# A change to a kernel

A Trainium2 kernel in Tile for eight cores. Each change is traced through the code before it is run; then its result is given, and at the end why.

## The inputs

From the reference program:

~~~python
kernel_name = 'mk_hybrid_d1_jaxref_r8_0c09b9'
~~~

The reference program's inputs, by name, type and shape, before any split over the cores:

~~~text
L0_attn_a_x: bfloat16 [8, 512, 128]
L0_attn_a_w_attn: bfloat16 [384, 128]
L0_attn_a_w_proj: bfloat16 [128, 128]
L0_attn_b_A_log: bfloat16 [128, 16]
L0_attn_b_D: bfloat16 [128]
L0_attn_b_dt_proj_w: bfloat16 [128, 64]
L0_attn_b_dt_proj_b: bfloat16 [128]
L0_attn_b_x_proj_w: bfloat16 [64, 128]
L0_attn_b_B_proj_w: bfloat16 [16, 128]
L0_attn_b_C_proj_w: bfloat16 [16, 128]
L0_ffn_Wg: bfloat16 [128, 8]
L0_ffn_W1: bfloat16 [8, 128, 256]
L0_ffn_W2: bfloat16 [8, 128, 256]
L0_ffn_W3: bfloat16 [8, 256, 128]
~~~

## The kernel

This version passes the check below. Lines that stand in the diff are not repeated here, as marked.

~~~python
import numpy as np
import ml_dtypes
import concourse.bass as bass
from concourse import mybir
F32, BF, F16, I32 = mybir.dt.float32, mybir.dt.bfloat16, mybir.dt.float16, mybir.dt.int32
A = mybir.AluOpType
AF = mybir.ActivationFunctionType
X = mybir.AxisListType.X
T, D, NH, HD, E, H, NS, R = 512, 128, 16, 8, 8, 256, 16, 64
NEG = -1e30
HT = 256
def input_shard_spec():
    return {"L0_attn_a_x": (("core_a", "core_b", "hbm"), None, None)}
def _consts():
    inv = (1.0 / np.float32(10000.0) ** (np.arange(0, HD, 2, dtype=np.float32) / HD)).astype(np.float32)
    fr = np.outer(np.arange(T, dtype=np.float32), inv).astype(np.float32).astype(np.float64)
    row = np.arange(128) % HD
    cos = np.cos(fr)[:, row % 4].T
    sin = (np.sin(fr)[:, row % 4] * np.where(row < 4, 1.0, -1.0)[None, :]).T
    eye = np.eye(128)
    f = np.concatenate([eye, eye - 1.0 / 128, cos, sin], 1).astype(np.float32)
    r = np.arange(64)[:, None]
    j = np.arange(64)[None, :]
# ... lines 24 to 30 stand in the diff
            for jj in range(4):
                for s in slots:
                    for d in range(8):
# ... lines 34 to 40 stand in the diff
    V, S, G, PE = nc.vector, nc.scalar, nc.gpsimd, nc.tensor
    f_np, mk_np, h_np = _consts()
    f_d = nc.inline_tensor(f_np, name="cst_f32")
    mk_d = nc.inline_tensor(mk_np, name="cst_mask")
    h_d = nc.inline_tensor(h_np, name="cst_f16")
    out = outs[0]
    wp = tc.alloc_tile_pool(name="w", bufs=1)
    kp = tc.alloc_tile_pool(name="k", bufs=2)
    ps = tc.alloc_tile_pool(name="ps", bufs=8, space=bass.MemoryType.PSUM)
    sml = lambda: ps.tile([128, 512], F32, name="sml", tag="sml")
    S.preload_act_table_set("exp_and_others")
    xin = wp.tile([128, 2, 2, 128], BF, name="xin")
    nc.sync.dma_start(out=xin[:], in_=ins["L0_attn_a_x"].rearrange("o (h p c) d -> p (o h) c d", p=128, c=2))
# ... lines 54 to 68 stand in the diff
    wg_b = wp.tile([128, E], BF, name="wg_b")
    nc.scalar.dma_start(out=wg_b[:], in_=ins["L0_ffn_Wg"][:, :])
    w1 = wp.tile([128, E, H], BF, name="w1")
    w2 = wp.tile([128, E, H], BF, name="w2")
    w3 = wp.tile([128, E, 2, D], BF, name="w3")
    sraw = wp.tile([128, 4, 128], BF, name="sraw")
    nc.gpsimd.dma_start(out=sraw[:, 0, 0:R], in_=ins["L0_attn_b_dt_proj_w"][:, :])
    nc.gpsimd.dma_start(out=sraw[0:R, 1, :], in_=ins["L0_attn_b_x_proj_w"][:, :])
    nc.gpsimd.dma_start(out=sraw[0:NS, 2, :], in_=ins["L0_attn_b_B_proj_w"][:, :])
    nc.gpsimd.dma_start(out=sraw[0:NS, 3, :], in_=ins["L0_attn_b_C_proj_w"][:, :])
    colb = wp.tile([128, 2], BF, name="colb")
    nc.gpsimd.dma_start(out=colb[:, 0:1], in_=ins["L0_attn_b_D"].rearrange("(p o) -> p o", o=1))
    nc.gpsimd.dma_start(out=colb[:, 1:2], in_=ins["L0_attn_b_dt_proj_b"].rearrange("(p o) -> p o", o=1))
    alog = wp.tile([128, NS], BF, name="alog")
    nc.gpsimd.dma_start(out=alog[:], in_=ins["L0_attn_b_A_log"][:, :])
    nc.gpsimd.dma_start(out=w1[:], in_=ins["L0_ffn_W1"].rearrange("e d h -> d e h"))
    nc.gpsimd.dma_start(out=w2[:], in_=ins["L0_ffn_W2"].rearrange("e d h -> d e h"))
    nc.gpsimd.dma_start(out=w3[:], in_=ins["L0_ffn_W3"].rearrange("e (t p) d -> p e t d", p=128))
    warm = wp.tile([128, 512], BF, name="warm")
    V.memset(warm[:], 0.0)
    xa = wp.tile([128, 2, 64 + T], F16, name="xa")
    Kst = wp.tile([128, 4, 64 + T], F16, name="Kst")
    Qst = wp.tile([128, 4, T], F16, name="Qst")
    Vw = wp.tile([128, 8, NH, 17], F16, name="Vw")
    G.memset(xa[:, :, 0:64], 0.0)
    G.memset(Kst[:, :, 0:64], 0.0)
    G.memset(Vw[:, :, :, 16:17], 1.0)
    wT = wp.tile([128, 5, 128], BF, name="wT")
    wpT = wp.tile([128, 128], F32, name="wpT")
    identE = wp.tile([128, 128, E], F16, name="identE")
    x1 = wp.tile([128, 2, 2, 128], F32, name="x1")
    x2 = wp.tile([128, 2, 2, 128], F32, name="x2")
    x3 = wp.tile([128, 2, 2, 128], F32, name="x3")
    mine = wp.tile([128, 2, 256], BF, name="mine")
    nat = lambda ap: ap.rearrange("p (c t) -> p t c", c=2)
    tok2 = lambda ap: ap.rearrange("p (t c) -> p t c", c=2)
    cd = lambda ap: ap.rearrange("p (c d) -> p c d", c=2)
    def rsqrt(eng, q, var, rs):
# ... lines 107 to 113 stand in the diff
        eng.scalar_tensor_tensor(out=y1, in0=b, scalar=-2.38924456, in1=y0, op0=A.add, op1=A.mult)
# ... lines 115 to 121 stand in the diff
        rs = wp.tile([128, n], F32, name=f"rs{name}")
        for c in range(n):
# ... lines 124 to 130 stand in the diff
                        op0=A.subtract, op1=A.mult)
    def weave(main, side, per=1):
        for _ in main:
            for _ in range(per):
                if side is not None and next(side, 0) == 0:
                    side = None
        if side is not None:
            for _ in side:
                pass
    def warmup(n):
        w = sml()
# ... lines 142 to 156 stand in the diff
        for c in range(2):
            center(xn, xin[:, h], mv, rs, c, 2 * h)
        xt = sml()
        for c in range(2):
            PE.matmul(xt[:, c * 128:c * 128 + 128], xn[:, c, :], identf, start=True, stop=True)
        S.copy(tok2(xa[:, 0, cols]), nat(xt[:, 0:256]))
        V.tensor_tensor(out=tok2(xa[:, 1, cols]), in0=nat(xt[:, 0:256]), in1=tok2(xa[:, 0, cols]), op=A.subtract)
    def attn_qk(h):
        cols = slice(64 + HT * h, 64 + HT * h + HT)
        pas = [sml(), sml()]
        for l in range(2):
            for a in range(2):
                for i in range(2):
                    PE.matmul(pas[a][:, i * 256:(i + 1) * 256], wT[:, (0, 3, 1, 4)[2 * a + i], :], xa[:, l, cols],
                              start=(i == 0 and l == 0), stop=(l == 1), skip_group_check=True)
        return pas
    def attn_rope(h, pas):
        hl = kp.tile([128, 2, 2, HT], F16, name="hl", tag="hl")
        for a in range(2):
            t1 = kp.tile([128, 2, HT], F32, name="t1", tag="t1")
            V.tensor_tensor(out=t1[:], in0=pas[a][:].rearrange("p (a t) -> p a t", a=2), in1=cs[:, :, h, :], op=A.mult)
            r = kp.tile([128, HT], F32, name="r", tag="r")
            V.tensor_tensor(out=r[:], in0=t1[:, 0, :], in1=t1[:, 1, :], op=A.add)
            S.copy(hl[:, a, 0, :], r[:])
            if a == 0:
                r0 = r
            else:
                V.tensor_tensor(out=hl[:, 0, 1, :], in0=r0[:], in1=hl[:, 0, 0, :], op=A.subtract)
                V.tensor_tensor(out=hl[:, 1, 1, :], in0=r[:], in1=hl[:, 1, 0, :], op=A.subtract)
        return hl
    def attn_stack(h, hl):
        cols = slice(64 + HT * h, 64 + HT * h + HT)
        for a in range(2):
            sts = [sml(), sml()]
            for l in range(2):
                for t in range(4):
                    PE.matmul(sts[t // 2][:, (t % 2) * 256:(t % 2) * 256 + 256], sel[:, 2 * a + l, t, :], hl[:, a, l, :],
                              start=(t % 2 == 0 and l == 0), stop=(l == 1), skip_group_check=True)
            dst = Qst[:, :, HT * h:HT * h + HT] if a == 0 else Kst[:, :, cols]
            for g in range(2):
                S.copy(dst[:, 2 * g:2 * g + 2, :], sts[g][:].rearrange("p (t q) -> p t q", t=2))
    def attn_v(h):
        vps = sml()
        for i in range(4):
            b = 4 * h + i
            for l in range(2):
                PE.matmul(vps[:, i * 128:(i + 1) * 128], xa[:, l, 64 * b:64 * b + 128], wT[:, 2, :],
                          start=(i == 0 and l == 0), stop=(l == 1), skip_group_check=True)
        vv = vps[:].rearrange("p (w h d) -> p w h d", w=4, h=NH)
        S.copy(Vw[:, 4 * h:4 * h + 4, :, 0:8], vv)
# ... lines 207 to 288 stand in the diff
    xpf = wp.tile([R, 128], F32, name="xpf")
    wz = wp.tile([128, 128], F16, name="wz")
    wbs = wp.tile([128, 2, NS], BF, name="wbs")
    wbc = wp.tile([128, 2, NS, 8], BF, name="wbc")
    col = wp.tile([128, 2], F32, name="col")
    an = wp.tile([128, NS], F32, name="an")
    seld = wp.tile([128, 16, NS, 8], F16, name="seld")
    selA = wp.tile([128, 16, NS, 8], F16, name="selA")
    dg_ = wp.tile([128, 128], F32, name="dg_")
    onef = wp.tile([128, 128], F32, name="onef")
    Dbc = wp.tile([128, 128], F32, name="Dbc")
    def weights_rest():
        G.tensor_copy(wgf[:], wg_b[:])
        G.tensor_copy(xpf[:], sraw[0:R, 1, :])
        G.tensor_copy(col[:], colb[:])
        G.memset(onef[:], 1.0)
        p = sml()
        PE.matmul(p[:, 0:128], wraw[:, 3, :], ident, start=True, stop=True)
        S.copy(wpT[:], p[:, 0:128])
        yield 1
        G.tensor_scalar(out=dg_[:], in0=identf, scalar1=col[:, 0:1], scalar2=None, op0=A.mult)
        tp = sml()
        PE.matmul(tp[0:R, 0:128], sraw[:, 0, 0:R], ident, start=True, stop=True)
        S.copy(dtT[:], tp[0:R, 0:128])
        yield 1
        S.activation(an[:], alog[:], AF.Exp)
        G.tensor_copy(identE[:], ident.unsqueeze(2).to_broadcast([128, 128, E]))
        yield 1
        p2 = sml()
        PE.matmul(p2[:, 0:128], xpf[:], dtT[:], start=True, stop=True)
        S.copy(wz[:], p2[:, 0:128])
        G.tensor_scalar(out=an[:], in0=an[:], scalar1=-1.0, scalar2=None, op0=A.mult)
        yield 1
        p3 = sml()
        for i in range(2):
            PE.matmul(p3[:, i * 16:i * 16 + 16], sraw[0:NS, 2 + i, :], ident[0:NS, 0:NS], start=True, stop=True)
        S.copy(wbs[:], p3[:, 0:32].rearrange("p (a n) -> p a n", a=2))
        G.tensor_copy(wbc[:], wbs[:].unsqueeze(3).to_broadcast([128, 2, NS, 8]))
        yield 1
        p4 = sml()
        PE.matmul(p4[:, 0:E], cen, wgf[:], start=True, stop=True)
        S.copy(wg[:], p4[:, 0:E])
        yield 1
        p5 = sml()
        PE.matmul(p5[:, 0:128], onef[:], dg_[:], start=True, stop=True)
        S.copy(Dbc[:], p5[:, 0:128])
        yield 1
        G.tensor_copy(seld[:], ident.rearrange("p (i o d) -> p i o d", o=1, d=8).to_broadcast([128, 16, NS, 8]))
        G.tensor_tensor(out=selA[:], in0=seld[:], in1=an[:].unsqueeze(1).unsqueeze(3).to_broadcast([128, 16, NS, 8]), op=A.mult)
        yield 1
    def ffn_pre(x, name, r):
        xt = sml()
        for c in range(2):
            PE.matmul(xt[:, c * 128:c * 128 + 128], x[:, c, :], identf, start=True, stop=True)
        xf = kp.tile([128, HT], F32, name="xf", tag="xf")
        S.copy(xf[:], xt[:, 0:256])
        mv, rs = stats(x, 2, name)
        yield 1
        lg = sml()
# ... lines 348 to 363 stand in the diff
            PE.matmul(ht[:, c * 128:c * 128 + 128], xn[:, c, :], ident, start=True, stop=True)
        xh = kp.tile([128, HT], F16, name="xh", tag="xh")
        S.copy(xh[:], ht[:, 0:256])
        yield 1
        bc = lambda ap: ap.unsqueeze(2).to_broadcast([128, 2, E])
        s1 = kp.tile([128, 2, E], F32, name="s1", tag="s1")
        s2 = kp.tile([128, 2, E], F32, name="s2", tag="s2")
        w16 = kp.tile([128, 2, E], F16, name="w16", tag="w16")
        V.tensor_tensor(out=s1[:], in0=lv, in1=bc(mx[:, :, 0]), op=A.is_ge)
        V.tensor_tensor(out=s2[:], in0=lv, in1=bc(mx[:, :, 1]), op=A.is_ge)
        V.tensor_scalar(out=gt[:, 2, :], in0=gt[:, 1, :], scalar1=-0.5, scalar2=0.5, op0=A.mult, op1=A.add)
        V.tensor_tensor(out=s1[:], in0=s1[:], in1=bc(gt[:, 1, :]), op=A.mult)
        V.tensor_tensor(out=s2[:], in0=s2[:], in1=bc(gt[:, 2, :]), op=A.mult)
        V.tensor_tensor(out=w16[:], in0=s1[:], in1=s2[:], op=A.add)
        yield 1
        xs = kp.tile([128, E, 2, 128], F16, name="xs", tag="xs")
        dgs = []
        for c in range(2):
            dg = kp.tile([128, 128, E], F16, name="dg", tag="dg")
            V.tensor_tensor(out=dg[:], in0=identE[:], in1=w16[:, c, :].unsqueeze(1).to_broadcast([128, 128, E]), op=A.mult)
            dgs.append(dg)
        yield 1
        for g in range(2):
            for c in range(2):
                xp = sml()
                PE.matmul(xp[:], xn[:, c, :], dgs[c][:, :, 4 * g:4 * g + 4].rearrange("p m e -> p e m"), start=True, stop=True)
                S.copy(xs[:, 4 * g:4 * g + 4, c, :], xp[:].rearrange("p (e m) -> p e m", e=4))
            yield 1
        r.append((xh, xs))
    def ffn_main(x, dst, r):
        (xh, xs), = r
        hb = kp.tile([128, E, 2, HT], F16, name="hb", tag="hb")
        yp = sml()
        for k in range(E + 2):
            if k < E:
                e = k
                u = sml()
                for t in range(2):
                    PE.matmul(u[:, t * 256:t * 256 + 256], w1[:, e, t * 128:(t + 1) * 128], xh[:], start=True, stop=True)
                su = kp.tile([128, 512], F16, name="su", tag="su", bufs=3)
                S.activation(su[:], u[:], AF.Silu)
                v = sml()
                for t in range(2):
                    PE.matmul(v[:, t * 256:t * 256 + 256], w2[:, e, t * 128:(t + 1) * 128],
                              xs[:, e].rearrange("p c m -> p (c m)"), start=True, stop=True)
                V.tensor_tensor(out=hb[:, e].rearrange("p t m -> p (t m)"), in0=v[:], in1=su[:], op=A.mult)
            yield 1
            e = k - 2
            if e >= 0:
                for t in range(2):
                    for c in range(2):
                        PE.matmul(yp[:, c * 128:c * 128 + 128], hb[:, e, t, c * 128:c * 128 + 128], w3[:, e, t, :],
                                  start=(e == 0 and t == 0 and c == 0), stop=(e == E - 1 and t == 1), skip_group_check=True)
        V.tensor_tensor(out=dst, in0=cd(yp[:, 0:256]), in1=x, op=A.add)
        yield 1
    def ssm_pre(h, r):
        mv, rs = stats(x2[:, h], 2, f"c{h}")
        xn = kp.tile([128, 2, 128], F16, name="xn16", tag="xn16")
        for c in range(2):
            center(xn, x2[:, h], mv, rs, c)
        yield 1
        xr = kp.tile([128, 2, 128], F32, name="xr", tag="xr")
        G.tensor_tensor(out=xr[:], in0=xn[:], in1=Dbc[:].unsqueeze(1).to_broadcast([128, 2, 128]), op=A.mult)
        G.tensor_tensor(out=xr[:], in0=xr[:], in1=x2[:, h], op=A.add)
        ht = sml()
        for c in range(2):
            PE.matmul(ht[:, c * 128:c * 128 + 128], xn[:, c, :], ident, start=True, stop=True)
        xq = kp.tile([128, HT], F16, name="xq", tag="xq")
        S.copy(tok2(xq[:]), nat(ht[:, 0:256]))
        yield 1
        z = sml()
        PE.matmul(z[:, 0:256], wz[:], xq[:], start=True, stop=True)
        dl = kp.tile([128, HT], F32, name="dl", tag="dl")
        V.tensor_scalar(out=dl[:], in0=z[:, 0:256], scalar1=col[:, 1:2], scalar2=0.0, op0=A.add, op1=A.min)
        bp = sml()
        for i in range(2):
            PE.matmul(bp[:, i * 256:(i + 1) * 256], wbc[:, i].rearrange("p n d -> p (n d)"), xq[:], start=True, stop=True)
# ... lines 441 to 490 stand in the diff
                        o = c * 128 + (4 * (q - 1) + i) * 8
                        PE.matmul(yp[:, o:o + 8], hcp[:, i, c::2], sel8, start=True, stop=True)
            hcp = hc
            yield 1
        V.tensor_tensor(out=x3[:, h], in0=cd(yp[:, 0:256]), in1=xr[:], op=A.add)
# ... lines 496 to 502 stand in the diff
        attn_in(mv, rs, 1)
# ... lines 504 to 536 stand in the diff
                weave(ffn_main(x3[:, 1], cd(mine[:, 1]), pre["d1"]), None)
            every = wp.tile([128, 8, 256], BF, name=f"every{h}")
            with tc.collective(replica_groups=[list(range(8))], shared_outs=[every[:]], sems=1) as cc:
                (recv,) = cc.sems
                inc = cc.remote_dma_broadcast_einops(every[:], mine[:, h], remote_sem=recv, repeat="R p f -> S p R f")
                cc.wait_inc(recv, inc, acquire=[every[:]])
            nc.sync.dma_start(out=out[:, HT * h:HT * h + HT, :].rearrange("r (p c) d -> p r (c d)", c=2), in_=every[:])
    for p in (ps, kp, wp):
        p.release()
~~~

## The check

Each version is built for the chip and then run in the instruction-level simulator with its race detector on. The run must end, and the outputs must be finite and agree with the reference within bounds. A version can fail by a data race, a semaphore race, a deadlock, NaN or inf, wrong values, a read of memory that it has not written, or a refusal by the build. The simulator fills memory that was never written with NaN and refuses most reads of bytes that still belong to an earlier tile. Tile gives a tile its slot at its first write; tiles of one tag take their slots in the order in which the code first writes them, while other ready work may be reordered; a deadlock over slots is found when the kernel is built.

## Change 1, to the kernel above

~~~diff
--- before.py
+++ after.py
@@ -24,7 +24,8 @@
     tri = np.concatenate([np.where(j < r, NEG, 0.0), np.where(j > r, NEG, 0.0)], 1)
     first = tri.copy()
     first[:, :64] = NEG
-    mk = np.concatenate([np.concatenate([first, tri], 0), np.concatenate([tri, tri], 0)], 1).astype(ml_dtypes.bfloat16)
+    mk = np.concatenate([tri, first], 1)
+    mk = np.concatenate([mk, mk], 0).astype(ml_dtypes.bfloat16)
     sel = np.zeros((4, 4, 128, 128))
     for k, slots in enumerate(((0, 1), (2,), (0, 2), (1,))):
         for t in range(4):
@@ -34,7 +35,8 @@
                         sel[k, t, 32 * t + 8 * jj + d, 32 * jj + 8 * s + d] = 1.0
     d8 = np.zeros((128, 8))
     d8[np.arange(128), np.arange(128) % 8] = 1.0
-    h = np.concatenate([eye, d8, sel.transpose(2, 0, 1, 3).reshape(128, -1)], 1).astype(np.float16)
+    perm = np.eye(128)[:, (np.arange(128) // 8) * 8 + (np.arange(128) + 4) % 8]
+    h = np.concatenate([eye, perm, d8, sel.transpose(2, 0, 1, 3).reshape(128, -1)], 1).astype(np.float16)
     return f, mk, h
 def kernel(tc, ins, outs):
     nc = tc.nc
@@ -54,15 +56,15 @@
     wraw = wp.tile([128, 4, 128], BF, name="wraw")
     nc.scalar.dma_start(out=wraw[:, 0:3, :], in_=ins["L0_attn_a_w_attn"].rearrange("(c p) d -> p c d", p=128))
     hc_ = wp.tile([128, h_np.shape[1]], F16, name="hc_")
-    nc.sync.dma_start(out=hc_[:, 0:136], in_=h_d[:, 0:136])
-    ident, sel8 = hc_[:, 0:128], hc_[:, 128:136]
-    sel = hc_[:, 136:].rearrange("p (k t m) -> p k t m", k=4, t=4)
+    nc.sync.dma_start(out=hc_[:, 0:264], in_=h_d[:, 0:264])
+    ident, perm, sel8 = hc_[:, 0:128], hc_[:, 128:256], hc_[:, 256:264]
+    sel = hc_[:, 264:].rearrange("p (k t m) -> p k t m", k=4, t=4)
     cf = wp.tile([128, f_np.shape[1]], F32, name="cf")
     nc.scalar.dma_start(out=cf[:, 0:256], in_=f_d[:, 0:256])
     identf, cen = cf[:, 0:128], cf[:, 128:256]
     nc.sync.dma_start(out=cf[:, 256:], in_=f_d[:, 256:])
     cs = cf[:, 256:].rearrange("p (a h t) -> p a h t", a=2, h=2)
-    nc.scalar.dma_start(out=hc_[:, 136:], in_=h_d[:, 136:])
+    nc.scalar.dma_start(out=hc_[:, 264:], in_=h_d[:, 264:])
     mk = wp.tile([128, 2, 128], BF, name="mk")
     nc.sync.dma_start(out=mk[:], in_=mk_d.rearrange("p (v k) -> p v k", v=2))
     nc.sync.dma_start(out=wraw[:, 3, :], in_=ins["L0_attn_a_w_proj"][:, :])
@@ -107,7 +109,7 @@
         ve, y0, a, b, y1 = (q[:, i] for i in range(5))
         k = 0.703952253
         eng.tensor_scalar(out=ve, in0=var, scalar1=1e-5, scalar2=None, op0=A.add)
-        V.tensor_scalar(out=y0.bitcast(I32), in0=ve.bitcast(I32), scalar1=1, scalar2=None, op0=A.logical_shift_right)
+        eng.tensor_scalar(out=y0.bitcast(I32), in0=ve.bitcast(I32), scalar1=1, scalar2=None, op0=A.logical_shift_right)
         eng.tensor_scalar(out=y0.bitcast(I32), in0=y0.bitcast(I32), scalar1=-1, scalar2=0x5F1FFFF9, op0=A.mult, op1=A.add)
         eng.tensor_tensor(out=a, in0=y0, in1=y0, op=A.mult)
         eng.tensor_tensor(out=b, in0=a, in1=ve, op=A.mult)
@@ -115,7 +117,7 @@
         eng.tensor_tensor(out=a, in0=y1, in1=y1, op=A.mult)
         eng.scalar_tensor_tensor(out=b, in0=a, scalar=0.5 * k ** 3, in1=ve, op0=A.mult, op1=A.mult)
         eng.scalar_tensor_tensor(out=rs, in0=b, scalar=-1.5 * k, in1=y1, op0=A.add, op1=A.mult)
-    def stats(x, n, name):
+    def stats(x, n, name, eng=G):
         st = wp.tile([128, n, 6], F32, name=f"st{name}")
         mv = wp.tile([128, n, 2], F32, name=f"mv{name}")
         q = wp.tile([128, 5, n], F32, name=f"nq{name}")
@@ -124,7 +126,7 @@
             V.bn_stats(st[:, c, :], x[:, c, :])
         for c in range(n):
             V.bn_aggr(mv[:, c, :], st[:, c, :])
-        rsqrt(V, q, mv[:, :, 1], rs[:])
+        rsqrt(eng, q, mv[:, :, 1], rs[:])
         return mv, rs
     def center(dst, x, mv, rs, c, o=0):
         V.tensor_scalar(out=dst[:, c, :], in0=x[:, c, :], scalar1=mv[:, o + c, 0:1], scalar2=rs[:, o + c:o + c + 1],
@@ -142,15 +144,13 @@
         for _ in range(n):
             PE.matmul(w[:], warm[:, 0:128], warm[:], start=True, stop=True)
     def weights_attn():
-        wt_ps = sml()
-        for i in range(3):
-            PE.matmul(wt_ps[:, i * 128:(i + 1) * 128], wraw[:, i, :], ident, start=True, stop=True)
-        S.copy(wT[:, 0:3, :], wt_ps[:, 0:384].rearrange("p (a b) -> p a b", a=3))
-        for a in range(2):
-            src = wT[:, a, :].rearrange("p (h s d) -> p h s d", s=2, d=4)
-            dst = wT[:, 3 + a, :].rearrange("p (h s d) -> p h s d", s=2, d=4)
-            G.tensor_copy(dst[:, :, 0, :], src[:, :, 1, :])
-            G.tensor_copy(dst[:, :, 1, :], src[:, :, 0, :])
+        w0, w1_ = sml(), sml()
+        for i in range(2):
+            PE.matmul(w0[:, i * 128:(i + 1) * 128], wraw[:, i, :], ident, start=True, stop=True)
+            PE.matmul(w1_[:, i * 128:(i + 1) * 128], wraw[:, i, :], perm, start=True, stop=True)
+        PE.matmul(w0[:, 256:384], wraw[:, 2, :], ident, start=True, stop=True)
+        S.copy(wT[:, 0:3, :], w0[:, 0:384].rearrange("p (a b) -> p a b", a=3))
+        S.copy(wT[:, 3:5, :], w1_[:, 0:256].rearrange("p (a b) -> p a b", a=2))
     def attn_in(mv, rs, h):
         cols = slice(64 + HT * h, 64 + HT * h + HT)
         xn = kp.tile([128, 2, 128], F32, name="xnf", tag="xnf")
@@ -207,82 +207,91 @@
         V.tensor_tensor(out=Vw[:, 4 * h:4 * h + 4, :, 8:16], in0=vv, in1=Vw[:, 4 * h:4 * h + 4, :, 0:8], op=A.subtract)
     def core():
         sc, P, PT, yps, yTs, yls = {}, {}, {}, {}, {}, {}
-        for k in range(13):
+        def scores(k):
+            c, jj = k // 2, k % 2
+            bks = [sml(), sml()]
+            for t in range(4):
+                for jl in range(2):
+                    j = 2 * jj + jl
+                    for s in range(2):
+                        b = 2 * c + s
+                        PE.matmul(bks[jl][64 * s:64 * s + 64, t * 128:t * 128 + 128],
+                                  Qst[32 * j:32 * j + 32, t, 64 * b:64 * b + 64],
+                                  Kst[32 * j:32 * j + 32, t, 64 * b:64 * b + 128],
+                                  start=(t == 0), stop=False, skip_group_check=True)
+            nms = []
+            for s in range(2):
+                for jl in range(2):
+                    r = slice(64 * jl, 64 * jl + 64)
+                    PE.matmul(bks[jl][64 * s:64 * s + 64, :], ident[r, r],
+                              mk[r, int(k < 2 and s == 0), :].unsqueeze(1).to_broadcast([64, 4, 128]),
+                              start=False, stop=True, skip_group_check=True)
+            for jl in range(2):
+                nm = kp.tile([128, 4], F16, name="nm", tag="nm", bufs=6)
+                V.tensor_reduce(out=nm[:], in_=bks[jl][:].rearrange("p (h k) -> p h k", h=4), axis=X, op=A.max, negate=True)
+                nms.append(nm)
+            sc[k] = (bks, nms)
+        def expo(i):
+            P[i] = kp.tile([128, 8, 128], F16, name="P", tag="P", bufs=3)
+            for jl in range(2):
+                PE.matmul(sc[i][0][jl][:], ident, sc[i][1][jl][:].unsqueeze(2).to_broadcast([128, 4, 128]),
+                          start=False, stop=True, skip_group_check=True)
+                S.activation(P[i][:, 4 * jl:4 * jl + 4, :], sc[i][0][jl][:].rearrange("p (h k) -> p h k", h=4), AF.Exp,
+                             scale=float(HD ** -0.5))
+        def transp(i):
+            pt = ps.tile([128, 1024], F16, name="pt", tag="sml")
+            for n in range(8):
+                PE.transpose(pt[:, n * 128:n * 128 + 128], P[i][:, n, :], ident)
+            PT[i] = kp.tile([128, 8, 128], F16, name="PT", tag="PT", bufs=3)
+            (S.copy if i % 2 else V.tensor_copy)(PT[i][:], pt[:].rearrange("p (h q) -> p h q", h=8))
+        def pv(i):
+            c, jj = i // 2, i % 2
+            if jj == 0:
+                yps[c] = sml()
+            for n in range(8):
+                hd = 4 * (n % 4) + 2 * jj + n // 4
+                for s in range(2):
+                    PE.matmul(yps[c][64 * s:64 * s + 64, hd * 17:hd * 17 + 17], PT[i][:, n, 64 * s:64 * s + 64],
+                              Vw[:, 2 * c + s, hd, :], start=True, stop=True)
+            if jj:
+                yv = yps[c][:, 0:272].rearrange("p (h k) -> p h k", k=17)
+                rd = kp.tile([128, NH], F32, name="rd", tag="rd")
+                V.reciprocal(rd[:], yv[:, :, 16])
+                yl = kp.tile([128, NH, 8], F32, name="yl", tag="yl")
+                S.copy(yl[:], yv[:, :, 8:16])
+                V.tensor_tensor(out=yl[:], in0=yv[:, :, 0:8], in1=yl[:], op=A.add)
+                V.tensor_tensor(out=yl[:], in0=yl[:], in1=rd[:].unsqueeze(2).to_broadcast([128, NH, 8]), op=A.mult)
+                yls[c] = yl
+        def yt(c):
+            if c % 2 == 0:
+                yTs[c // 2] = kp.tile([128, HT], F32, name="yT", tag="yT")
+            yt_ps = sml()
+            PE.matmul(yt_ps[:, 0:128], yls[c][:].rearrange("p h d -> p (h d)"), identf, start=True, stop=True)
+            S.copy(yTs[c // 2][:, (c % 2) * 128:(c % 2) * 128 + 128], yt_ps[:, 0:128])
+        def proj(h):
+            pr = sml()
+            for c in range(2):
+                PE.matmul(pr[:, c * 128:c * 128 + 128], yTs[h][:, c::2], wpT[:], start=True, stop=True)
+            V.tensor_tensor(out=x1[:, h], in0=cd(pr[:, 0:256]), in1=xin[:, h], op=A.add)
+        for k in range(12):
+            if 0 <= k - 3 < 8:
+                pv(k - 3)
+                yield 1
             if k < 8:
-                c, jj = k // 2, k % 2
-                sc[k] = [sml(), sml()]
-                for t in range(4):
-                    for jl in range(2):
-                        j = 2 * jj + jl
-                        for s in range(2):
-                            b = 2 * c + s
-                            PE.matmul(sc[k][jl][64 * s:64 * s + 64, t * 128:t * 128 + 128],
-                                      Qst[32 * j:32 * j + 32, t, 64 * b:64 * b + 64],
-                                      Kst[32 * j:32 * j + 32, t, 64 * b:64 * b + 128],
-                                      start=(t == 0), stop=False, skip_group_check=True)
-                nms = []
-                for jl in range(2):
-                    PE.matmul(sc[k][jl][:], ident, mk[:, min(c, 1), :].unsqueeze(1).to_broadcast([128, 4, 128]),
-                              start=False, stop=True, skip_group_check=True)
-                    nm = kp.tile([128, 4], F16, name="nm", tag="nm", bufs=6)
-                    V.tensor_reduce(out=nm[:], in_=sc[k][jl][:].rearrange("p (h k) -> p h k", h=4), axis=X, op=A.max,
-                                    negate=True)
-                    nms.append(nm)
-                sc[k] = (sc[k], nms)
-            yield 1
-            i = k - 1
-            if 0 <= i < 8:
-                P[i] = kp.tile([128, 8, 128], F16, name="P", tag="P", bufs=3)
-                for jl in range(2):
-                    PE.matmul(sc[i][0][jl][:], ident, sc[i][1][jl][:].unsqueeze(2).to_broadcast([128, 4, 128]),
-                              start=False, stop=True, skip_group_check=True)
-                    S.activation(P[i][:, 4 * jl:4 * jl + 4, :], sc[i][0][jl][:].rearrange("p (h k) -> p h k", h=4), AF.Exp,
-                                 scale=float(HD ** -0.5))
-            yield 1
-            i = k - 2
-            if 0 <= i < 8:
-                pt = ps.tile([128, 1024], F16, name="pt", tag="sml")
-                for n in range(8):
-                    PE.transpose(pt[:, n * 128:n * 128 + 128], P[i][:, n, :], ident)
-                PT[i] = kp.tile([128, 8, 128], F16, name="PT", tag="PT", bufs=3)
-                (S.copy if i % 2 else V.tensor_copy)(PT[i][:], pt[:].rearrange("p (h q) -> p h q", h=8))
-            yield 1
-            i = k - 5
-            if 0 <= i < 8 and i % 4 == 3:
-                h = i // 4
-                pr = sml()
-                for c in range(2):
-                    PE.matmul(pr[:, c * 128:c * 128 + 128], yTs[h][:, c::2], wpT[:], start=True, stop=True)
-                V.tensor_tensor(out=x1[:, h], in0=cd(pr[:, 0:256]), in1=xin[:, h], op=A.add)
-                yield 2 + h
-            i = k - 4
-            if 0 <= i < 8 and i % 2:
-                c, h = i // 2, i // 4
-                if c % 2 == 0:
-                    yTs[h] = kp.tile([128, HT], F32, name="yT", tag="yT")
-                yt_ps = sml()
-                PE.matmul(yt_ps[:, 0:128], yls[c][:].rearrange("p h d -> p (h d)"), identf, start=True, stop=True)
-                S.copy(yTs[h][:, (c % 2) * 128:(c % 2) * 128 + 128], yt_ps[:, 0:128])
-            i = k - 3
-            if 0 <= i < 8:
-                c, jj = i // 2, i % 2
-                if jj == 0:
-                    yps[c] = sml()
-                for n in range(8):
-                    hd = 4 * (n % 4) + 2 * jj + n // 4
-                    for s in range(2):
-                        PE.matmul(yps[c][64 * s:64 * s + 64, hd * 17:hd * 17 + 17], PT[i][:, n, 64 * s:64 * s + 64],
-                                  Vw[:, 2 * c + s, hd, :], start=True, stop=True)
-                if jj:
-                    yv = yps[c][:, 0:272].rearrange("p (h k) -> p h k", k=17)
-                    rd = kp.tile([128, NH], F32, name="rd", tag="rd")
-                    V.reciprocal(rd[:], yv[:, :, 16])
-                    yl = kp.tile([128, NH, 8], F32, name="yl", tag="yl")
-                    S.copy(yl[:], yv[:, :, 8:16])
-                    V.tensor_tensor(out=yl[:], in0=yv[:, :, 0:8], in1=yl[:], op=A.add)
-                    V.tensor_tensor(out=yl[:], in0=yl[:], in1=rd[:].unsqueeze(2).to_broadcast([128, NH, 8]), op=A.mult)
-                    yls[c] = yl
-            yield 1
+                scores(k)
+                yield 1
+            if k - 3 >= 0 and (k - 3) % 2:
+                yt((k - 3) // 2)
+                yield 1
+            if 0 <= k - 1 < 8:
+                expo(k - 1)
+                yield 3 if k == 8 else 1
+            if k == 6 or k == 10:
+                proj(int(k == 10))
+                yield 2
+            if 0 <= k - 2 < 8:
+                transp(k - 2)
+                yield 1
     wgf = wp.tile([128, E], F32, name="wgf")
     wg = wp.tile([128, E], F32, name="wg")
     dtT = wp.tile([R, 128], F32, name="dtT")
@@ -348,16 +357,18 @@
         for c in range(2):
             PE.matmul(lg[:, c * 8:c * 8 + 8], xf[:, c * 128:c * 128 + 128], wg[:], start=True, stop=True)
         lv = lg[:, 0:16].rearrange("p (c e) -> p c e", c=2)
-        xn = kp.tile([128, 2, 128], F16, name="xn16", tag="xn16")
-        for c in range(2):
-            center(xn, x, mv, rs, c)
         yield 1
         mx = kp.tile([128, 2, 8], F32, name="mx", tag="mx")
         for c in range(2):
             V.max(mx[:, c, :], lv[:, c, :])
         gt = kp.tile([128, 3, 2], F32, name="gt", tag="gt")
         V.tensor_tensor(out=gt[:, 0, :], in0=mx[:, :, 0], in1=mx[:, :, 1], op=A.subtract)
+        yield 1
+        xn = kp.tile([128, 2, 128], F16, name="xn16", tag="xn16")
+        for c in range(2):
+            center(xn, x, mv, rs, c)
         V.tensor_tensor(out=gt[:, 0, :], in0=gt[:, 0, :], in1=rs[:], op=A.mult)
+        yield 1
         S.activation(gt[:, 1, :], gt[:, 0, :], AF.Tanh, scale=0.5)
         ht = sml()
         for c in range(2):
@@ -441,50 +452,59 @@
         BC = kp.tile([128, 2, HT], F16, name="BC", tag="BC")
         S.copy(BC[:], bp[:].rearrange("p (a t) -> p a t", a=2))
         r.append((xr, xq, dl, BC))
-    def ssm_delta(r):
+    def ssm_exps(r):
         xr, xq, dl, BC = r[0]
         S.activation(dl[:], dl[:], AF.Exp)
         S.activation(dl[:], dl[:], AF.Ln, bias=1.0)
+        yield 1
         dd = kp.tile([128, 2, HT], F16, name="dd", tag="dd")
         V.tensor_scalar(out=dd[:, 0, :], in0=dl[:], scalar1=0.001, scalar2=0.1, op0=A.max, op1=A.min)
         V.tensor_tensor(out=dd[:, 1, :], in0=dd[:, 0, :], in1=xq[:], op=A.mult)
         r.append(dd)
+        yield 1
+        abs_ = []
+        for q in range(4):
+            ab = kp.tile([128, 4, HT], F16, name="ab", tag="ab", bufs=8)
+            abs_.append(ab)
+            for g in range(2):
+                da = sml()
+                for i in range(2):
+                    PE.matmul(da[:, i * 256:(i + 1) * 256], selA[:, 4 * q + 2 * g + i].rearrange("p n d -> p (n d)"),
+                              dd[:, 0, :], start=True, stop=True)
+                S.activation(ab[:, 2 * g:2 * g + 2, :], da[:].rearrange("p (i t) -> p i t", i=2), AF.Exp)
+            yield 1
+        r.append(abs_)
     hss = [wp.tile([128, 16, HT], F16, name=f"hs{h}") for h in range(2)]
-    def ssm_main(h, r, finish_acts=None):
-        (xr, xq, dl, BC), dd = r
+    def ssm_rep(r, q):
+        xr_ = kp.tile([128, 4, HT], F16, name="xrep", tag="xrep", bufs=3)
+        for g in range(2):
+            da = sml()
+            for i in range(2):
+                PE.matmul(da[:, i * 256:(i + 1) * 256], seld[:, 4 * q + 2 * g + i].rearrange("p n d -> p (n d)"),
+                          r[1][:, 1, :], start=True, stop=True)
+            S.copy(xr_[:, 2 * g:2 * g + 2, :], da[:].rearrange("p (i t) -> p i t", i=2))
+        return xr_
+    def ssm_scan(h, r):
+        (xr, xq, dl, BC), dd, abs_ = r
         yp = sml()
         hs = hss[h]
-        tiles = []
-        for q in range(4):
-            ab = kp.tile([128, 4, HT], F16, name="ab", tag="ab", bufs=4)
-            xr_ = kp.tile([128, 4, HT], F16, name="xrep", tag="xrep", bufs=4)
-            for w, ddi, dst in ((selA, 0, ab), (seld, 1, xr_)):
-                for g in range(2):
-                    da = sml()
-                    for i in range(2):
-                        PE.matmul(da[:, i * 256:(i + 1) * 256], w[:, 4 * q + 2 * g + i].rearrange("p n d -> p (n d)"),
-                                  dd[:, ddi, :], start=True, stop=True)
-                    src = da[:].rearrange("p (i t) -> p i t", i=2)
-                    if ddi:
-                        S.copy(dst[:, 2 * g:2 * g + 2, :], src)
-                    else:
-                        S.activation(dst[:, 2 * g:2 * g + 2, :], src, AF.Exp)
-            tiles.append((ab, xr_))
-        if finish_acts:
-            finish_acts()
+        reps = [ssm_rep(r, 0)]
         for q in range(5):
             if q < 4:
-                ab, xr_ = tiles[q]
+                ab = abs_[q]
                 bb = kp.tile([128, 4, HT], F16, name="bb", tag="bb")
-                V.tensor_tensor(out=bb[:], in0=xr_[:], in1=BC[:, 0, :].unsqueeze(1).to_broadcast([128, 4, HT]), op=A.mult)
+                V.tensor_tensor(out=bb[:], in0=reps[q][:], in1=BC[:, 0, :].unsqueeze(1).to_broadcast([128, 4, HT]), op=A.mult)
+                if q < 3:
+                    reps.append(ssm_rep(r, q + 1))
+                yield 1
                 hc = kp.tile([128, 4, HT], F16, name="hc", tag="hc")
                 for g in range(2):
                     for i in (2 * g, 2 * g + 1):
                         init = 0.0 if h == 0 else hss[0][:, 4 * q + i, HT - 1:HT]
                         V.tensor_tensor_scan(hs[:, 4 * q + i, :], ab[:, i, :], bb[:, i, :], init, A.mult, A.add)
+                        yield 1
                     G.tensor_tensor(out=hc[:, 2 * g:2 * g + 2, :], in0=hs[:, 4 * q + 2 * g:4 * q + 2 * g + 2, :],
                                     in1=BC[:, 1, :].unsqueeze(1).to_broadcast([128, 2, HT]), op=A.mult)
-                    yield 1
             if q > 0:
                 for i in range(4):
                     for c in range(2):
@@ -496,7 +516,7 @@
         yield 1
     with tc.manual_schedule(engines={mybir.EngineType.PE, mybir.EngineType.Activation, mybir.EngineType.DVE}):
         warmup(8)
-        mv, rs = stats(xin[:].rearrange("p h c d -> p (h c) d"), 4, "a")
+        mv, rs = stats(xin[:].rearrange("p h c d -> p (h c) d"), 4, "a", V)
         weights_attn()
         attn_in(mv, rs, 0)
         pas0 = attn_qk(0)
@@ -504,33 +524,49 @@
         hl0 = attn_rope(0, pas0)
         pas1 = attn_qk(1)
         attn_stack(0, hl0)
+        hl1 = attn_rope(1, pas1)
         attn_v(0)
-        hl1 = attn_rope(1, pas1)
         co, side = core(), weights_rest()
         next(co)
         attn_stack(1, hl1)
         attn_v(1)
-        pre = {}
+        pre = {k: [] for k in ("b0", "b1", "c0", "c1", "d0", "d1")}
+        silu = lambda: S.preload_act_table_set("silu_and_others")
+        nlx = lambda: S.preload_act_table_set("natural_log_exp_and_others")
+        def chain(*gs):
+            for g in gs:
+                if callable(g):
+                    g()
+                else:
+                    yield from g
         for tag in co:
+            if tag == 3:
+                break
             if tag == 2:
                 for _ in side:
                     pass
-                pre["b0"] = []
                 side = ffn_pre(x1[:, 0], "b0", pre["b0"])
-            elif tag == 1:
+            else:
                 next(side, 0)
-        for _ in side:
+        weave(co, side, 2)
+        silu()
+        weave(ffn_main(x1[:, 0], x2[:, 0], pre["b0"]), ffn_pre(x1[:, 1], "b1", pre["b1"]))
+        m = ffn_main(x1[:, 1], x2[:, 1], pre["b1"])
+        s_ = ssm_pre(0, pre["c0"])
+        for _ in range(5):
+            next(m)
+            next(s_, 0)
+        for _ in s_:
             pass
-        S.preload_act_table_set("silu_and_others")
-        pre["b1"], pre["c0"], pre["c1"], pre["d0"], pre["d1"] = [], [], [], [], []
-        weave(ffn_main(x1[:, 0], x2[:, 0], pre["b0"]), ffn_pre(x1[:, 1], "b1", pre["b1"]))
-        weave(ffn_main(x1[:, 1], x2[:, 1], pre["b1"]), ssm_pre(0, pre["c0"]))
-        S.preload_act_table_set("natural_log_exp_and_others")
-        ssm_delta(pre["c0"])
-        weave(ssm_main(0, pre["c0"]), ssm_pre(1, pre["c1"]))
-        ssm_delta(pre["c1"])
-        weave(ssm_main(1, pre["c1"], lambda: S.preload_act_table_set("silu_and_others")),
-              ffn_pre(x3[:, 0], "d0", pre["d0"]))
+        weave(chain(nlx, ssm_exps(pre["c0"]), silu), None)
+        sA = ssm_scan(0, pre["c0"])
+        for _ in m:
+            next(sA)
+            next(sA)
+        nlx()
+        weave(sA, chain(ssm_pre(1, pre["c1"]), ssm_exps(pre["c1"])))
+        silu()
+        weave(ssm_scan(1, pre["c1"]), ffn_pre(x3[:, 0], "d0", pre["d0"]))
         weave(ffn_main(x3[:, 0], cd(mine[:, 0]), pre["d0"]), ffn_pre(x3[:, 1], "d1", pre["d1"]))
         for h in range(2):
             if h:
~~~

### Trace

1. Hunks in order.
 - Mask constant `mk`: now two stacked copies of `[tri, first]`, 128 x 256.
 - `perm` is added. `h` is 128+128+8+2048 = 2312 columns wide, and the offsets 264 follow.
 - `rsqrt`: the shift goes from `V` to `eng`.
 - `stats`: gains `eng=G`; only the "a" call passes `V`.
 - `weights_attn`: perm matmuls replace the G copies; tiles `w0`, `w1_`, tag `sml`.
 - `core`: split into functions, new order, mask in 64 x 64 tiles.
 - `ffn_pre`: two more yields, `center` later.
 - SSM: `ssm_exps`, `ssm_rep`, `ssm_scan`; `ab` has 8 bufs, `xrep` 3.
 - Driver: new weave order and table preloads.

2. Constants. `idx[m] = (m // 8) * 8 + (m + 4) % 8` gives 4,5,6,7,0,1,2,3 for m = 0..7. Column m of `perm` is e_idx[m], so `w1_` holds the transposed weight with the halves of each 8 swapped, as the removed copies did. `hc_[:, 0:264]` and `hc_[:, 264:]` cover all 2312 columns, and `sel` gets its 2048. `w0` uses 384 columns and `w1_` 256, one bank each. Nothing accumulates, so each `start=True` is harmless to finished data. The layout is right.

3. Mask values. Variant 0 is `tri`, variant 1 is `first`, and rows 0..63 equal rows 64..127. `int(k < 2 and s == 0)` picks `first` only for block b = 0. The old code gave `first` to partitions 0..63 for c = 0 and `tri` elsewhere. The values agree.

4. Score accumulation flags. At t = 0 each pair (jl, s) issues `start=True` on bank jl, partitions 64s..64s+63, which are two whole quadrants. Later t and the mask use `start=False` over the set or cleared columns. The groups are sound.

5. Do different row tiles meet in one bank? QK reads rows `32 * j`; for jj = 1, j = 2 goes to bank 0 from rows 64..95. The mask for jl = 0 reads rows 0..63 and writes bank 0 too. The old mask used all 128 rows and so shared rows with every QK. The Trainium skill's PSUM page says different row tiles must not access one bank at the same time, and its measurement is for tiles of one tiling mode. QK uses K = 32 and the mask K = 64, so the modes differ; the Trainium skill does not say how that case behaves. Within one mode every bank has a single row tile: j for QK, jl for the mask. The risk stays open.

6. Core order by hand.
 - k = 0: scores(0).
 - k = 1: scores(1), expo(0).
 - k = 2: scores(2), expo(1), transp(0).
 - k = 3: pv(0), scores(3), expo(2), transp(1).
 - k = 6: pv(3), scores(6), yt(1), expo(5), proj(0), transp(4). yt(0) ran at k = 4, so `yTs[0]` is full.
 - k = 8: pv(5), yt(2), expo(7) with yield 3, transp(6).
 - k = 10: pv(7), yt(3), proj(1).
 - k = 11 does nothing.
 Each read follows its write. The first `next(co)` runs scores(0), which needs blocks 0 and 1 only, before `attn_stack(1, hl1)`.

7. Slots of `sml`, eight. Worst point in core: two score pairs (4), `yps` (1), one transient, and the side's `lg` plus one transient, so 8 at most. In the scan: `yp` of `m`, `yp` of `sA`, `u`, `v` and one or two `da`, so 6. No cycle shows.

8. Drivers. `break` on tag 3 leaves `co` alive, and `weave(co, side, 2)` resumes it. `ffn_main` yields 11 times; five are taken, six remain, and `next(sA)` runs 12 times. `sA` yields 4 x 6 + 1 + 1 = 26, so no StopIteration. `r` holds the tuple, `dd` and `abs_` before the scan unpacks three. `chain` calls the preloads and delegates to generators. `x2[:, 1]` is finished when `m` ends, before `ssm_pre(1, ...)`; `x3[:, 0]` is finished before `ffn_pre(x3[:, 0], ...)`.

9. Tags. `ab` keeps 4 tiles of half 0 and 4 of half 1: eight slots. `xrep` has at most two live of 3; `hc` and `hcp` fill two; `dd`, `BC`, `dl` and `xr` hold two each. Net growth is about 4 x 2048 - 2048 + 256 = 6400 bytes per partition. The printed tiles come to roughly 190 KiB, well below 208 KiB.

10. Tables. The last attention Exp precedes the yield 3, and `silu()` follows. `ssm_exps` runs after `nlx`, with `silu()` before `m` resumes. The second `ssm_exps` is woven with `sA`, which only copies on ScalarE. Consistent.

11. `rsqrt` on GpSimd. Six `stats` calls now take `eng=G`. The new operand is `eng.tensor_scalar(out=y0.bitcast(I32), in0=ve.bitcast(I32), scalar1=1, ..., op0=A.logical_shift_right)`. Is a 32-bit shift legal on this engine? All operands are in SBUF, so PSUM is not at issue. The Trainium skill's DVE scalar-operand page describes exact raw-bit shifts for VectorE. Its GPSIMD page says the ordinary elementwise path computes in fp32 and excepts only the integer add; it gives no raw-bit mode there. The printed helper took an engine argument yet fixed just this line to `V`, while every neighbour shown used `eng`. No other printed G instruction is a bitwise op.

12. Were the shift instead done through fp32, the integer would be rounded to 24 bits, and the seed would still be near; values would hardly move. So the question is legality rather than accuracy.

13. Weighing. Arithmetic, order, slots and tables close. Two places stay open: the mask's row tiles against QK's in one bank, and the 32-bit logical shift moved to GpSimd. The second comes first, at the build, and the old line's pinned `V` is the printed evidence for an operand rule. The forecast is a refusal of that instruction, with the bank conflict second; neither is proved by a stated rule.

Verdict before the run: the build refuses it (chance of passing: 36 in 100).

### Result

The version was refused by the build.

~~~text
AssertionError: tensor_scalar on nc.gpsimd: op0=logical_shift_right and op1=bypass must each be one of bypass, add, subtract, mult, max, min, is_equal, is_gt, is_ge, is_le, is_lt, the Pool engine's TENSOR_SCALAR op set (neuron-cc: NCC_IXCG966 "Instruction engine check failed (Pool)"; a bit-vector op pair is a Vector-engine-only form there, NCC_IBIR766). not_equal and the bit-vector ops run on nc.vector.tensor_scalar; divide, pow, mod and abs_max on neither engine's tensor_scalar
~~~

## Trying a fix

Steps 11 and 13 of the trace already found this: `rsqrt` issues its shift through `eng`, and `stats` now passes `eng=G`. The message names that `tensor_scalar` on `nc.gpsimd`: `op0=logical_shift_right` with `op1=bypass` is outside the Pool set. A repair must put this one shift back on `V`.

~~~diff
--- before.py
+++ after.py
@@ -110,5 +110,5 @@
         k = 0.703952253
         eng.tensor_scalar(out=ve, in0=var, scalar1=1e-5, scalar2=None, op0=A.add)
-        eng.tensor_scalar(out=y0.bitcast(I32), in0=ve.bitcast(I32), scalar1=1, scalar2=None, op0=A.logical_shift_right)
+        V.tensor_scalar(out=y0.bitcast(I32), in0=ve.bitcast(I32), scalar1=1, scalar2=None, op0=A.logical_shift_right)
         eng.tensor_scalar(out=y0.bitcast(I32), in0=y0.bitcast(I32), scalar1=-1, scalar2=0x5F1FFFF9, op0=A.mult, op1=A.add)
         eng.tensor_tensor(out=a, in0=y0, in1=y0, op=A.mult)
~~~

The shift returns to the engine that takes it, while the add, mult and multiply-add steps stay on `eng`; add and mult are in the listed set. Risks remain: `scalar_tensor_tensor` on GpSimd may be refused next, since the build stopped before it, the integer step with 0x5F1FFFF9 now runs there, the mask's 64-row matmuls share banks with the 32-row QK matmuls, and the eight `sml` slots may deadlock under the new fixed order. Chance of passing: 52 in 100.

The patched version was refused by the build.

~~~text
ValueError: I-744: Engine Pool is invalid for TensorScalarPtr instruction. Must be DVE. A scalar_tensor_tensor runs only on the Vector engine (DVE), and the compiler refuses the program. Use nc.vector.scalar_tensor_tensor
~~~

### A second try, on top of the first

The first cause was right and its fault is gone: the shift is no longer refused. The stop at it had hidden a second engine fault. The message says that Pool is invalid for TensorScalarPtr and that a `scalar_tensor_tensor` runs only on DVE. `rsqrt` issues three through `eng`, writing `y1`, `b` and `rs`, and all calls of `stats` but the "a" one now leave `eng=G`, the default that the change added. While `rsqrt(V, ...)` stood there, `eng` was the Vector engine. A repair must remove all three from Pool. Each is a scalar step followed by a tensor multiply, so `eng.tensor_scalar` with add or mult and `eng.tensor_tensor` with mult give the same expression. Moving them to `V` would also do, but the split keeps the arithmetic on GpSimd, as the change intends.

~~~diff
--- before.py
+++ after.py
@@ -114,8 +114,11 @@
         eng.tensor_tensor(out=a, in0=y0, in1=y0, op=A.mult)
         eng.tensor_tensor(out=b, in0=a, in1=ve, op=A.mult)
-        eng.scalar_tensor_tensor(out=y1, in0=b, scalar=-2.38924456, in1=y0, op0=A.add, op1=A.mult)
+        eng.tensor_scalar(out=b, in0=b, scalar1=-2.38924456, scalar2=None, op0=A.add)
+        eng.tensor_tensor(out=y1, in0=b, in1=y0, op=A.mult)
         eng.tensor_tensor(out=a, in0=y1, in1=y1, op=A.mult)
-        eng.scalar_tensor_tensor(out=b, in0=a, scalar=0.5 * k ** 3, in1=ve, op0=A.mult, op1=A.mult)
-        eng.scalar_tensor_tensor(out=rs, in0=b, scalar=-1.5 * k, in1=y1, op0=A.add, op1=A.mult)
+        eng.tensor_scalar(out=b, in0=a, scalar1=0.5 * k ** 3, scalar2=None, op0=A.mult)
+        eng.tensor_tensor(out=b, in0=b, in1=ve, op=A.mult)
+        eng.tensor_scalar(out=b, in0=b, scalar1=-1.5 * k, scalar2=None, op0=A.add)
+        eng.tensor_tensor(out=rs, in0=b, in1=y1, op=A.mult)
     def stats(x, n, name, eng=G):
         st = wp.tile([128, n, 6], F32, name=f"st{name}")
~~~

No `scalar_tensor_tensor` is left in `rsqrt`, and add and mult are in Pool's listed set. Overwriting `b` in place is safe, because its old value is not read again. No tile is added. Three risks remain: the integer step with 0x5F1FFFF9 on Pool, the 64-row mask matmuls sharing banks with 32-row QK matmuls, and the eight `sml` slots under the fixed order. None is shown to fail, so passing is somewhat likelier than not. Chance of passing: 66 in 100.

The patched version passed the check.

The run confirms, for the check and not on a chip, that Pool takes the rest of `rsqrt`, the integer step included. The patch cures the fault and gives up one part of the change: the shift stays on the Vector engine, so each Pool chain crosses there and back. The first try's "must put this one shift back on `V`" is too strong: a form in listed ops would also meet the message.

## Why change 1 failed

The first message gives the rule: Pool's `tensor_scalar` takes a closed op list, and bit-vector ops run on `nc.vector`. The second gives another: the fused scalar-and-tensor form exists only on the Vector engine, whatever its ops are. So `A.add` and `A.mult` pass on Pool in `tensor_scalar`, even both in one instruction as in the integer step, and `A.mult` passes in `tensor_tensor`; the same ops are refused there in a `scalar_tensor_tensor`.

By the printed order the first `rsqrt` call on Pool comes from `stats(x, 2, name)` in `ffn_pre` for "b0"; the "a" call passes `V` and is legal. In the kernel before the change, `rsqrt(V, ...)` protected the fused lines and the shift alike; the pinned `V.tensor_scalar` kept the shift on `V` a second time.

On a chip. The build refuses this version, so no program exists and nothing reaches a chip.

The trace in hindsight. The forecast was right. Step 11 decided it: it found the shift moved to GpSimd, the six `stats` calls that default to `eng=G`, and the old line pinned to `V` beside neighbours on `eng`. Step 13 rightly put the build first.

Step 11 treated the shift alone and passed over the three `scalar_tensor_tensor` calls that `eng=G` also moves to Pool; the second message shows that the build refuses those too. Its legality verdict was a guess from the pinned `V`, which the first message settles.

The doubt of step 5 stays: the patched version keeps the 64-row mask matmuls beside the 32-row QK matmuls in one bank. The check accepts them there, which settles nothing about the chip.

To carry over. When a helper's engine argument is switched to GpSimd, check every instruction in it: the ops of each `tensor_scalar` against Pool's op set, and whether the instruction itself, such as `scalar_tensor_tensor`, exists there at all. A line pinned to `V` among `eng` lines, above all a bitwise shift, should be presumed pinned for legality until shown otherwise; neighbours on `eng` are no proof of legality if every earlier call passed `V`.
